# A change to a kernel

A Trainium2 kernel in Tile for eight cores. Each change is traced through the code before it is run; then its result is given, and at the end why.

## The inputs

From the reference program:

~~~python
kernel_name = 'mk_adaln_d1_jaxref_r8_ad3f20'
_drawn_inputs = setup_float32
def setup_float32(seed: int=0):
    np.random.seed(seed)
    _w = jnp.asarray
    def _L0_attn_setup():
        import jax, jax.numpy as jnp
        import numpy as np
        NUM_HEADS = 16
        LN_EPS = 1e-05
        key = jax.random.key(0)
        ks = jax.random.split(key, 5)
        B, S, E = (4, 128, 128)
        x = jax.random.normal(ks[0], (B, S, E), dtype=jnp.float32)
        Wq = jax.random.normal(ks[1], (E, E), dtype=jnp.float32) * E ** (-0.5)
        Wk = jax.random.normal(ks[2], (E, E), dtype=jnp.float32) * E ** (-0.5)
        Wv = jax.random.normal(ks[3], (E, E), dtype=jnp.float32) * E ** (-0.5)
        Wo = jax.random.normal(ks[4], (E, E), dtype=jnp.float32) * E ** (-0.5)
        gamma = jnp.ones((E,), dtype=jnp.float32)
        beta = jnp.zeros((E,), dtype=jnp.float32)
        return {'x': x, 'Wq': Wq, 'Wk': Wk, 'Wv': Wv, 'Wo': Wo, 'gamma': gamma, 'beta': beta}
    _L0_attn_in = _L0_attn_setup()
    def _L0_ffn_setup():
        import jax, jax.numpy as jnp
        import numpy as np
        E, K = (8, 2)
        key = jax.random.key(0)
        ks = jax.random.split(key, 5)
        B, S, H, I = (2, 128, 128, 512)
        scale_h = 1.0 / np.sqrt(H)
        scale_i = 1.0 / np.sqrt(I)
        return {'hidden_states': jax.random.normal(ks[0], (B, S, H), jnp.float32), 'conf_w': jax.random.normal(ks[1], (E, H), jnp.float32) * 0.1 * scale_h, 'conf_b': jnp.zeros((E,), jnp.float32), 'gate_w': jax.random.normal(ks[2], (E, I, H), jnp.float32) * scale_h, 'up_w': jax.random.normal(ks[3], (E, I, H), jnp.float32) * scale_h, 'down_w': jax.random.normal(ks[4], (E, H, I), jnp.float32) * scale_i, 'wealth': jnp.ones((E,), jnp.float32)}
    _L0_ffn_in = _L0_ffn_setup()
    _L0_c = _w((lambda *s: np.random.randn(*s).astype(np.float32) * 0.05)(8, 128))
    _L0_wmod = _w((lambda *s: np.random.randn(*s).astype(np.float32) * 0.05)(128, 6 * 128) * 128 ** (-0.5))
    _d = {'L0_attn_x': _L0_attn_in['x'], 'L0_attn_Wq': _L0_attn_in['Wq'], 'L0_attn_Wk': _L0_attn_in['Wk'], 'L0_attn_Wv': _L0_attn_in['Wv'], 'L0_attn_Wo': _L0_attn_in['Wo'], 'L0_attn_gamma': _L0_attn_in['gamma'], 'L0_attn_beta': _L0_attn_in['beta'], 'L0_ffn_conf_w': _L0_ffn_in['conf_w'], 'L0_ffn_conf_b': _L0_ffn_in['conf_b'], 'L0_ffn_gate_w': _L0_ffn_in['gate_w'], 'L0_ffn_up_w': _L0_ffn_in['up_w'], 'L0_ffn_down_w': _L0_ffn_in['down_w'], 'L0_ffn_wealth': _L0_ffn_in['wealth'], 'L0_c': _L0_c, 'L0_wmod': _L0_wmod}
    _x0 = _d['L0_attn_x']
    _d['L0_attn_x'] = jax.random.normal(jax.random.fold_in(jax.random.key(0), 1), (8, 512, 128), dtype=_x0.dtype)
    del _x0
    return _d
def setup_float32(seed=0):
    import zlib
    import numpy as np
    out = dict(_drawn_inputs(seed))
    spreads = {'L0_attn_gamma': (1.0, 0.2),
     'L0_attn_beta': (0.0, 0.33),
     'L0_ffn_conf_b': (0.0, 0.1),
     'L0_ffn_wealth': (1.0, 0.2)}
    factors = {}
    for name, (base, spread) in spreads.items():
        noise = np.random.default_rng([zlib.crc32(name.encode()), seed]).standard_normal(out[name].shape)
        drawn = base * np.exp(spread * noise) if base else spread * noise
        out[name] = jnp.asarray(drawn.astype(out[name].dtype))
    for name, factor in factors.items():
        out[name] = (out[name] * factor).astype(out[name].dtype)
    return out
def setup_inputs():
    return {k: jnp.asarray(v).astype(jnp.bfloat16) for k, v in setup_float32(0).items()}
~~~

## The kernel

This version passes the check below.

~~~python
import concourse.bass as bass
import concourse.tile as tile
from concourse import mybir
F32 = mybir.dt.float32
BF = mybir.dt.bfloat16
AF = mybir.ActivationFunctionType
OP = mybir.AluOpType
AX = mybir.AxisListType
CORES = ("core_a", "core_b", "hbm")
GROUP = [list(range(8))]
EPS = 1e-5
SCALE = 8 ** -0.5
LOW = -3.0e38
def input_shard_spec():
    return {
        "L0_attn_x": (CORES, None, None),
        "L0_c": (CORES, None),
        "L0_ffn_gate_w": (CORES, None, None),
        "L0_ffn_up_w": (CORES, None, None),
        "L0_ffn_down_w": (CORES, None, None),
    }
def kernel(tc, ins, outs):
    nc = tc.nc
    V, S, T, G = nc.vector, nc.scalar, nc.tensor, nc.gpsimd
    out = outs[0]
    x_d = ins["L0_attn_x"]
    with tc.sbuf_pool(name="cst", bufs=1) as cst, tc.sbuf_pool(name="wk", bufs=3) as wk, \
            tc.psum_pool(name="sc", bufs=2) as scp, tc.psum_pool(name="w", bufs=2) as wp, \
            tc.psum_pool(name="ms", bufs=1) as msp, tc.psum_pool(name="op", bufs=1) as opp:
        def t(shape, dt, name):
            return cst.tile(shape, dt, name=name)
        S.preload_act_table_set("exp_and_others")
        x_b = t([128, 4, 128], BF, "x_b")
        xv = x_d[0].rearrange("(t p) e -> p t e", p=128)
        nc.sync.dma_start(out=x_b[:, 0], in_=xv[:, 0])
        c_col = t([128, 1], BF, "c_col")
        nc.scalar.dma_start(out=c_col[:], in_=ins["L0_c"][:, :].rearrange("o p -> p o"))
        wmod = t([128, 768], BF, "wmod")
        nc.sync.dma_start(out=wmod[:], in_=ins["L0_wmod"][:, :])
        raw = {}
        for n in ("Wk", "Wq", "Wv"):
            raw[n] = t([128, 128], BF, "raw" + n)
            nc.sync.dma_start(out=raw[n][:], in_=ins["L0_attn_" + n][:, :])
        nc.sync.dma_start(out=x_b[:, 1:4], in_=xv[:, 1:4])
        raw["Wo"] = t([128, 128], BF, "rawWo")
        nc.sync.dma_start(out=raw["Wo"][:], in_=ins["L0_attn_Wo"][:, :])
        gam = t([128, 1], BF, "gam")
        nc.sync.dma_start(out=gam[:], in_=ins["L0_attn_gamma"][:].unsqueeze(1))
        bet = t([128, 1], BF, "bet")
        nc.sync.dma_start(out=bet[:], in_=ins["L0_attn_beta"][:].unsqueeze(1))
        ident = t([128, 128], BF, "ident")
        V.memset(ident[:], 0.0)
        G.affine_select(out=ident[:], in_=ident[:], compare_op=OP.not_equal, fill=1.0, base=0,
                        pattern=[[-1, 128]], channel_multiplier=1)
        mhalf = t([128, 4], F32, "mhalf")
        V.memset(mhalf[:], -0.5)
        m16 = t([128, 16], F32, "m16")
        V.memset(m16[:], SCALE)
        G.affine_select(out=m16[:], in_=m16[:], compare_op=OP.is_ge, fill=0.0, base=0,
                        pattern=[[-8, 16]], channel_multiplier=1)
        G.affine_select(out=m16[:], in_=m16[:], compare_op=OP.is_ge, fill=0.0, base=7,
                        pattern=[[8, 16]], channel_multiplier=-1)
        hm = t([128, 4], F32, "hm")
        V.tensor_reduce(out=hm[:], in_=m16[:].rearrange("p (j r) -> p r j", r=4), axis=AX.X, op=OP.add)
        caus = t([128, 128], BF, "caus")
        V.memset(caus[:], 1.0)
        Vp = t([128, 4, 16, 9], BF, "Vp")
        V.memset(Vp[:], 1.0)
        def rstd(rs, var, n):
            G.tensor_scalar(out=rs, in0=var, scalar1=EPS, scalar2=None, op0=OP.add)
            G.tensor_tensor(out=rs, in0=rs, in1=mhalf[:, 0:n], op=OP.pow)
        rs1 = t([128, 4], F32, "rs1")
        mv1 = t([128, 4, 2], F32, "mv1")
        st1 = t([128, 4, 6], F32, "st1")
        def stats1(lo, hi):
            for b in range(lo, hi):
                V.bn_stats(out=st1[:, b], in_=x_b[:, b])
                V.bn_aggr(out=mv1[:, b], in_=st1[:, b])
            rstd(rs1[:, lo:hi], mv1[:, lo:hi, 1], hi - lo)
        stats1(0, 1)
        mod = t([128, 6], F32, "mod")
        sil = t([128, 1], BF, "sil")
        sg = t([128, 1], F32, "sg")
        S.activation(out=sg[:], in_=c_col[:], func=AF.Tanh, scale=0.5)
        V.scalar_tensor_tensor(out=sil[:], in0=sg[:], scalar=1.0, in1=c_col[:], op0=OP.add, op1=OP.mult)
        mps = msp.tile([128, 6], F32, name="ms")
        for k in range(6):
            T.matmul(out=mps[:, k:k + 1], lhsT=wmod[:, k * 128:(k + 1) * 128], rhs=sil[:], start=True, stop=True)
        V.tensor_scalar(out=mod[:], in0=mps[:], scalar1=0.5, scalar2=None, op0=OP.mult)
        V.tensor_scalar(out=mod[:, 1:2], in0=mod[:, 1:2], scalar1=1.0, scalar2=None, op0=OP.add)
        G.affine_select(out=caus[:], in_=caus[:], compare_op=OP.is_ge, fill=0.0, base=0,
                        pattern=[[1, 128]], channel_multiplier=-1)
        ones1 = t([1, 128], BF, "ones1")
        G.memset(ones1[:], 1.0)
        top = t([128, 8], F32, "top")
        G.memset(top[:], LOW)
        cent = t([128, 128], BF, "cent")
        G.memset(cent[:], -1.0 / 128)
        G.affine_select(out=cent[:], in_=cent[:], compare_op=OP.not_equal, fill=127.0 / 128, base=0,
                        pattern=[[-1, 128]], channel_multiplier=1)
        gw = t([128, 4, 128], BF, "gw")
        nc.sync.dma_start(out=gw[:], in_=ins["L0_ffn_gate_w"][0].rearrange("(p c) h -> p c h", c=4))
        uw = t([128, 4, 128], BF, "uw")
        nc.sync.dma_start(out=uw[:], in_=ins["L0_ffn_up_w"][0].rearrange("(p c) h -> p c h", c=4))
        dw = t([128, 128, 4], BF, "dw")
        nc.sync.dma_start(out=dw[:], in_=ins["L0_ffn_down_w"][0].rearrange("h (p c) -> h p c", c=4))
        cw = t([8, 128], BF, "cw")
        nc.sync.dma_start(out=cw[:], in_=ins["L0_ffn_conf_w"][:, :])
        cb_row = t([1, 8], BF, "cb_row")
        nc.sync.dma_start(out=cb_row[:], in_=ins["L0_ffn_conf_b"][:].unsqueeze(0))
        wl = t([128, 8], BF, "wl")
        nc.sync.dma_start(out=wl[:], in_=ins["L0_ffn_wealth"][:].unsqueeze(0).broadcast_to([128, 8]))
        hT = t([128, 512], BF, "hT")
        WT = {n: t([128, 128], BF, n + "T") for n in ("Wq", "Wk", "Wv", "Wo", "Wg", "Wc")}
        QT = t([128, 512], BF, "QT")
        KT = t([128, 4, 512], BF, "KT")
        mine = t([128, 1536], BF, "mine")
        every = t([128, 8, 1536], BF, "every")
        xb = t([128, 4, 128], F32, "xb")
        x1 = t([128, 4, 128], F32, "x1")
        h2T = t([128, 512], BF, "h2T")
        hcT = t([128, 8, 512], BF, "hcT")
        cmb = t([128, 4, 8], BF, "cmb")
        cwT = t([128, 8], BF, "cwT")
        wlh = t([128, 8], F32, "wlh")
        gbb = t([128, 128], F32, "gbb")
        wps = wp.tile([128, 4, 128], BF, name="w")
        for i, n in enumerate(("Wk", "Wq", "Wv")):
            T.transpose(out=wps[:, i], in_=raw[n][:], identity=ident[:])
            S.copy(out=WT[n][:], in_=wps[:, i])
        def qkv(b):
            sl = slice(b * 128, (b + 1) * 128)
            z = wk.tile([128, 128], BF, name="z1")
            V.tensor_scalar(out=z[:], in0=x_b[:, b], scalar1=mv1[:, b, 0:1], scalar2=rs1[:, b:b + 1],
                            op0=OP.subtract, op1=OP.mult)
            zps = msp.tile([128, 128], BF, name="ms")
            T.transpose(out=zps[:], in_=z[:], identity=ident[:])
            V.tensor_scalar(out=hT[:, sl], in0=zps[:], scalar1=mod[:, 1:2], scalar2=mod[:, 0:1], op0=OP.mult, op1=OP.add)
            ps = wp.tile([128, 3, 128], F32, name="w")
            T.matmul(out=ps[:, 0], lhsT=WT["Wk"][:], rhs=hT[:, sl], start=True, stop=True)
            T.matmul(out=ps[:, 1], lhsT=WT["Wq"][:], rhs=hT[:, sl], start=True, stop=True)
            T.matmul(out=ps[:, 2], lhsT=hT[:, sl], rhs=WT["Wv"][:], start=True, stop=True)
            V.tensor_tensor(out=KT[:, :, sl], in0=ps[:, 0].unsqueeze(1).broadcast_to([128, 4, 128]),
                            in1=hm[:].unsqueeze(2).broadcast_to([128, 4, 128]), op=OP.mult)
            (S.copy if b == 0 else V.tensor_copy)(out=QT[:, sl], in_=ps[:, 1])
            V.tensor_copy(out=Vp[:, b, :, 0:8], in_=ps[:, 2].rearrange("p (d h) -> p h d", h=16))
        exps = []
        obank = opp.tile([128, 2, 256], F32, name="O")
        def attention(qb):
            O = obank[:, qb % 2, 0:144].rearrange("p (h d) -> p h d", d=9)
            order = [qb] + list(range(qb))
            for n, kb in enumerate(order):
                for hh in range(2):
                    sp = scp.tile([128, 2, 4, 128], F32, name="sc")
                    for r in range(4):
                        for jj in range(2):
                            j = 2 * hh + jj
                            T.matmul(out=sp[:, jj, r], lhsT=KT[32 * j:32 * j + 32, r, kb * 128:(kb + 1) * 128],
                                     rhs=QT[32 * j:32 * j + 32, qb * 128:(qb + 1) * 128], start=True, stop=True)
                    P = wk.tile([128, 8, 128], BF, name="P", bufs=4)
                    exps.append(S.activation(out=P[:], in_=sp[:].rearrange("p a b q -> p (a b) q"), func=AF.Exp))
                    if kb == qb:
                        if qb == 0:
                            V.tensor_tensor(out=P[:], in0=P[:], in1=caus[:].unsqueeze(1).broadcast_to([128, 8, 128]), op=OP.mult)
                        else:
                            G.affine_select(out=P[:], in_=P[:], compare_op=OP.is_ge, fill=0.0, base=0,
                                            pattern=[[0, 8], [1, 128]], channel_multiplier=-1)
                    for i in range(8):
                        h = 8 * hh + i
                        T.matmul(out=O[:, h], lhsT=P[:, i], rhs=Vp[:, kb, h], start=(n == 0 and h == 0), stop=(n == qb),
                                 skip_group_check=True)
            return O
        def soft(O):
            rec = wk.tile([128, 16], F32, name="rec")
            V.reciprocal(out=rec[:], in_=O[:, :, 8])
            a = wk.tile([128, 16, 8], BF, name="a", bufs=4)
            V.tensor_tensor(out=a[:], in0=O[:, :, 0:8], in1=rec[:].unsqueeze(2).broadcast_to([128, 16, 8]), op=OP.mult)
            return a
        def after_table(i):
            for x in exps:
                tc.add_manual_dep(i.ins, x.ins.name, mybir.DependencyInfo(mybir.DependencyClass.NoSync, mybir.DependencyReason.DATA),
                                  reason="table")
        def chain(qb, a):
            sl = slice(qb * 128, (qb + 1) * 128)
            af = a[:].rearrange("p h d -> p (h d)")
            zp2 = msp.tile([128, 128], BF, name="ms")
            T.transpose(out=zp2[:], in_=af, identity=ident[:])
            lnT = wk.tile([128, 128], BF, name="lnT")
            V.tensor_copy(out=lnT[:], in_=zp2[:])
            st2 = wk.tile([128, 6], F32, name="st2")
            V.bn_stats(out=st2[:], in_=af)
            mv2 = wk.tile([128, 2], F32, name="mv2")
            V.bn_aggr(out=mv2[:], in_=st2[:])
            rs2 = wk.tile([128, 1], F32, name="rs2")
            rstd(rs2[:], mv2[:, 1:2], 1)
            ops = msp.tile([128, 128], F32, name="ms")
            T.matmul(out=ops[:], lhsT=lnT[:], rhs=WT["Wc"][:], start=True, stop=True)
            V.scalar_tensor_tensor(out=x1[:, qb], in0=ops[:], scalar=rs2[:], in1=xb[:, qb], op0=OP.mult, op1=OP.add)
            st3 = wk.tile([128, 6], F32, name="st3")
            V.bn_stats(out=st3[:], in_=x1[:, qb])
            mv3 = wk.tile([128, 2], F32, name="mv3")
            V.bn_aggr(out=mv3[:], in_=st3[:])
            rs3 = wk.tile([128, 1], F32, name="rs3")
            rstd(rs3[:], mv3[:, 1:2], 1)
            z3 = wk.tile([128, 128], BF, name="z3")
            V.tensor_scalar(out=z3[:], in0=x1[:, qb], scalar1=mv3[:, 0:1], scalar2=rs3[:], op0=OP.subtract, op1=OP.mult)
            zp3 = msp.tile([128, 128], BF, name="ms")
            T.transpose(out=zp3[:], in_=z3[:], identity=ident[:])
            V.tensor_scalar(out=h2T[:, sl], in0=zp3[:], scalar1=mod[:, 4:5], scalar2=mod[:, 3:4],
                            op0=OP.mult, op1=OP.add)
            lps = msp.tile([128, 8], F32, name="ms")
            T.matmul(out=lps[:], lhsT=h2T[:, sl], rhs=cwT[:], start=True, stop=False)
            T.matmul(out=lps[:], lhsT=ones1[:], rhs=cb_row[:], start=False, stop=True)
            th = wk.tile([128, 8], F32, name="th")
            S.activation(out=th[:], in_=lps[:], func=AF.Tanh, scale=0.5)
            bid = wk.tile([128, 8], F32, name="bid")
            V.scalar_tensor_tensor(out=bid[:], in0=th[:], scalar=1.0, in1=wlh[:], op0=OP.add, op1=OP.mult)
            m8 = wk.tile([128, 8], F32, name="m8")
            V.max(out=m8[:], in_=bid[:])
            mid = wk.tile([128, 1], F32, name="mid")
            V.tensor_scalar(out=mid[:], in0=m8[:, 0:1], scalar1=m8[:, 1:2], scalar2=-0.5, op0=OP.add, op1=OP.mult)
            tw = wk.tile([128, 8], F32, name="tw")
            S.activation(out=tw[:], in_=bid[:], func=AF.Tanh, bias=mid[:])
            V.tensor_copy(out=top[:, 0:2], in_=m8[:, 0:2])
            rep = wk.tile([128, 8], F32, name="rep")
            V.match_replace(out=rep[:], in_to_replace=top[:], in_values=bid[:], imm_value=LOW)
            V.tensor_scalar(out=rep[:], in0=rep[:], scalar1=LOW / 2, scalar2=0.5, op0=OP.is_le, op1=OP.mult)
            V.scalar_tensor_tensor(out=cmb[:, qb], in0=tw[:], scalar=1.0, in1=rep[:], op0=OP.add, op1=OP.mult)
            for q in range(2):
                bps = msp.tile([128, 4, 128], F32, name="ms")
                for e in range(4):
                    T.matmul(out=bps[:, e], lhsT=cmb[:, qb, 4 * q + e:4 * q + e + 1].broadcast_to([128, 128]), rhs=ident[:],
                             start=True, stop=True)
                V.tensor_tensor(out=hcT[:, 4 * q:4 * q + 4, sl], in0=bps[:], in1=h2T[:, sl].unsqueeze(1).broadcast_to([128, 4, 128]),
                                op=OP.mult)
        def expert_weights():
            for i, src in enumerate((lambda c: gw[:, c, :], lambda c: uw[:, c, :], lambda c: dw[:, :, c])):
                ps = wp.tile([128, 512], BF, name="w")
                for c in range(4):
                    T.transpose(out=ps[:, c * 128:(c + 1) * 128], in_=src(c), identity=ident[:])
                V.tensor_copy(out=mine[:, i * 512:(i + 1) * 512], in_=ps[:])
            with tc.collective(replica_groups=GROUP, shared_outs=[every[:]], sems=1) as cc:
                (recv,) = cc.sems
                cc.remote_dma_broadcast_einops(every[:], mine[:], remote_sem=recv, repeat="R p f -> S p R f")
                cc.wait_inc(recv, 16, acquire=[every[:]])
        def clampgate(dst, src, n, nm):
            m = t([128, n], F32, "cg" + nm)
            s = t([128, n], F32, "cs" + nm)
            V.tensor_scalar(out=m[:], in0=src, scalar1=-1.0, scalar2=0.5, op0=OP.mult, op1=OP.max)
            V.tensor_tensor(out=m[:], in0=src, in1=m[:], op=OP.max)
            V.tensor_scalar(out=s[:], in0=src, scalar1=0.0, scalar2=0.5, op0=OP.is_ge, op1=OP.subtract)
            V.tensor_tensor(out=dst, in0=m[:], in1=s[:], op=OP.mult)
        def out_weights():
            V.tensor_scalar(out=mod[:, 4:5], in0=mod[:, 4:5], scalar1=1.0, scalar2=None, op0=OP.add)
            ga = t([128, 1], F32, "ga")
            ga2 = t([128, 1], F32, "ga2")
            V.tensor_scalar(out=ga2[:], in0=mod[:, 2:3], scalar1=2.0, scalar2=None, op0=OP.mult)
            clampgate(ga[:], ga2[:], 1, "a")
            V.tensor_scalar(out=raw["Wo"][:], in0=raw["Wo"][:], scalar1=ga[:], scalar2=None, op0=OP.mult)
            ps = wp.tile([128, 128], BF, name="w")
            T.transpose(out=ps[:], in_=raw["Wo"][:], identity=ident[:])
            V.tensor_copy(out=WT["Wo"][:], in_=ps[:])
            V.tensor_scalar(out=WT["Wg"][:], in0=WT["Wo"][:], scalar1=gam[:], scalar2=None, op0=OP.mult)
            ps = wp.tile([128, 3, 128], F32, name="w")
            T.matmul(out=ps[:, 0], lhsT=cent[:], rhs=WT["Wg"][:], start=True, stop=True)
            T.matmul(out=ps[:, 1], lhsT=bet[:].broadcast_to([128, 128]), rhs=WT["Wo"][:], start=True, stop=True)
            V.tensor_copy(out=WT["Wc"][:], in_=ps[:, 0])
            V.tensor_tensor(out=xb[:], in0=x_b[:], in1=ps[:, 1].unsqueeze(1).broadcast_to([128, 4, 128]), op=OP.add)
            cps = wp.tile([128, 8], BF, name="w")
            T.transpose(out=cps[:], in_=cw[:], identity=ident[0:8, 0:8])
            V.tensor_copy(out=cwT[:], in_=cps[:])
            V.tensor_scalar(out=wlh[:], in0=wl[:], scalar1=0.5, scalar2=None, op0=OP.mult)
        def ffn_gate():
            gps = wp.tile([128, 128], F32, name="w")
            T.matmul(out=gps[:], lhsT=sil[:].broadcast_to([128, 128]), rhs=wmod[:, 640:768], start=True, stop=True)
            clampgate(gbb[:], gps[:], 128, "b")
        qkv(0)
        O = attention(0)
        stats1(1, 4)
        qkv(1)
        a0 = soft(O)
        O = attention(1)
        out_weights()
        qkv(2)
        chain(0, a0)
        qkv(3)
        a1 = soft(O)
        O = attention(2)
        expert_weights()
        chain(1, a1)
        a2 = soft(O)
        O = attention(3)
        chain(2, a2)
        a3 = soft(O)
        ffn_gate()
        chain(3, a3)
        unit = 0
        for g in range(4):
            sl = slice(g * 128, (g + 1) * 128)
            y = obank[:, g % 2, 0:128]
            for e in range(8):
                if unit % 3 == 2:
                    gt = wp.tile([128, 4, 128], F32, name="w")[:]
                    ut = wp.tile([128, 4, 128], F32, name="w")[:]
                else:
                    gu = scp.tile([128, 2, 4, 128], F32, name="sc")
                    gt, ut = gu[:, 0], gu[:, 1]
                unit += 1
                for c in range(4):
                    T.matmul(out=gt[:, c], lhsT=every[:, e, c * 128:(c + 1) * 128], rhs=h2T[:, sl], start=True, stop=True)
                for c in range(4):
                    T.matmul(out=ut[:, c], lhsT=every[:, e, 512 + c * 128:512 + (c + 1) * 128], rhs=hcT[:, e, sl],
                             start=True, stop=True)
                sg_ = wk.tile([128, 4, 128], BF, name="sg_")
                after_table(S.activation(out=sg_[:], in_=gt, func=AF.Silu))
                hid = wk.tile([128, 4, 128], BF, name="hid")
                V.tensor_tensor(out=hid[:], in0=ut, in1=sg_[:], op=OP.mult)
                for c in range(4):
                    T.matmul(out=y, lhsT=hid[:, c], rhs=every[:, e, 1024 + c * 128:1024 + (c + 1) * 128],
                             start=(e == 0 and c == 0), stop=(e == 7 and c == 3), skip_group_check=True)
            yg = wk.tile([128, 128], F32, name="yg")
            V.tensor_tensor(out=yg[:], in0=y, in1=gbb[:], op=OP.mult)
            res = wk.tile([128, 128], BF, name="res")
            V.tensor_tensor(out=res[:], in0=yg[:], in1=x1[:, g], op=OP.add)
            allr = t([128, 8, 128], BF, "allr%d" % g)
            with tc.collective(replica_groups=GROUP, shared_outs=[allr[:]], sems=1) as cc:
                (recv2,) = cc.sems
                cc.remote_dma_broadcast_einops(allr[:], res[:], remote_sem=recv2, repeat="R p f -> S p R f")
                cc.wait_inc(recv2, 16, acquire=[allr[:]])
            nc.sync.dma_start(out=out[:, sl, :].rearrange("r p e -> p r e"), in_=allr[:])
~~~

## The check

Each version is built for the chip and then run in the instruction-level simulator with its race detector on. The run must end, and the outputs must be finite and agree with the reference within bounds. A version can fail by a data race, a semaphore race, a deadlock, NaN or inf, wrong values, a read of memory that it has not written, or a refusal by the build. The simulator fills memory that was never written with NaN and refuses most reads of bytes that still belong to an earlier tile. Tile gives a tile its slot at its first write; tiles of one tag take their slots in the order in which the code first writes them, while other ready work may be reordered; a deadlock over slots is found when the kernel is built. The race detector takes semaphore waits and drains, with what follows from them, as order. Queue order serves between TensorE's matmuls and transposes, except in the row-tile case below; on another engine it does not order a compute instruction's write after an earlier compute instruction's read, whatever the distance. It also counts as data races, when nothing orders them, two engines on one PSUM bank and 32-partition quadrant, reads included; two matmuls from different row tiles of one tiling mode into one bank and quadrant; and two Pool instructions in which different Q7 cores both read or both write the same 16 partitions, the cores being counted from each operand's start partition. A wait on an engine's compute instruction covers its earlier compute instructions. Most reads of SBUF or PSUM bytes last written under another tensor's name are refused, padding included.

## Change 1, to the kernel above

~~~diff
--- before.py
+++ after.py
@@ -29,12 +29,12 @@
             tc.psum_pool(name="ms", bufs=1) as msp, tc.psum_pool(name="op", bufs=1) as opp:
         def t(shape, dt, name):
             return cst.tile(shape, dt, name=name)
-        S.preload_act_table_set("exp_and_others")
         x_b = t([128, 4, 128], BF, "x_b")
         xv = x_d[0].rearrange("(t p) e -> p t e", p=128)
         nc.sync.dma_start(out=x_b[:, 0], in_=xv[:, 0])
         c_col = t([128, 1], BF, "c_col")
         nc.scalar.dma_start(out=c_col[:], in_=ins["L0_c"][:, :].rearrange("o p -> p o"))
+        S.preload_act_table_set("exp_and_others")
         wmod = t([128, 768], BF, "wmod")
         nc.sync.dma_start(out=wmod[:], in_=ins["L0_wmod"][:, :])
         raw = {}
@@ -48,56 +48,6 @@
         nc.sync.dma_start(out=gam[:], in_=ins["L0_attn_gamma"][:].unsqueeze(1))
         bet = t([128, 1], BF, "bet")
         nc.sync.dma_start(out=bet[:], in_=ins["L0_attn_beta"][:].unsqueeze(1))
-        ident = t([128, 128], BF, "ident")
-        V.memset(ident[:], 0.0)
-        G.affine_select(out=ident[:], in_=ident[:], compare_op=OP.not_equal, fill=1.0, base=0,
-                        pattern=[[-1, 128]], channel_multiplier=1)
-        mhalf = t([128, 4], F32, "mhalf")
-        V.memset(mhalf[:], -0.5)
-        m16 = t([128, 16], F32, "m16")
-        V.memset(m16[:], SCALE)
-        G.affine_select(out=m16[:], in_=m16[:], compare_op=OP.is_ge, fill=0.0, base=0,
-                        pattern=[[-8, 16]], channel_multiplier=1)
-        G.affine_select(out=m16[:], in_=m16[:], compare_op=OP.is_ge, fill=0.0, base=7,
-                        pattern=[[8, 16]], channel_multiplier=-1)
-        hm = t([128, 4], F32, "hm")
-        V.tensor_reduce(out=hm[:], in_=m16[:].rearrange("p (j r) -> p r j", r=4), axis=AX.X, op=OP.add)
-        caus = t([128, 128], BF, "caus")
-        V.memset(caus[:], 1.0)
-        Vp = t([128, 4, 16, 9], BF, "Vp")
-        V.memset(Vp[:], 1.0)
-        def rstd(rs, var, n):
-            G.tensor_scalar(out=rs, in0=var, scalar1=EPS, scalar2=None, op0=OP.add)
-            G.tensor_tensor(out=rs, in0=rs, in1=mhalf[:, 0:n], op=OP.pow)
-        rs1 = t([128, 4], F32, "rs1")
-        mv1 = t([128, 4, 2], F32, "mv1")
-        st1 = t([128, 4, 6], F32, "st1")
-        def stats1(lo, hi):
-            for b in range(lo, hi):
-                V.bn_stats(out=st1[:, b], in_=x_b[:, b])
-                V.bn_aggr(out=mv1[:, b], in_=st1[:, b])
-            rstd(rs1[:, lo:hi], mv1[:, lo:hi, 1], hi - lo)
-        stats1(0, 1)
-        mod = t([128, 6], F32, "mod")
-        sil = t([128, 1], BF, "sil")
-        sg = t([128, 1], F32, "sg")
-        S.activation(out=sg[:], in_=c_col[:], func=AF.Tanh, scale=0.5)
-        V.scalar_tensor_tensor(out=sil[:], in0=sg[:], scalar=1.0, in1=c_col[:], op0=OP.add, op1=OP.mult)
-        mps = msp.tile([128, 6], F32, name="ms")
-        for k in range(6):
-            T.matmul(out=mps[:, k:k + 1], lhsT=wmod[:, k * 128:(k + 1) * 128], rhs=sil[:], start=True, stop=True)
-        V.tensor_scalar(out=mod[:], in0=mps[:], scalar1=0.5, scalar2=None, op0=OP.mult)
-        V.tensor_scalar(out=mod[:, 1:2], in0=mod[:, 1:2], scalar1=1.0, scalar2=None, op0=OP.add)
-        G.affine_select(out=caus[:], in_=caus[:], compare_op=OP.is_ge, fill=0.0, base=0,
-                        pattern=[[1, 128]], channel_multiplier=-1)
-        ones1 = t([1, 128], BF, "ones1")
-        G.memset(ones1[:], 1.0)
-        top = t([128, 8], F32, "top")
-        G.memset(top[:], LOW)
-        cent = t([128, 128], BF, "cent")
-        G.memset(cent[:], -1.0 / 128)
-        G.affine_select(out=cent[:], in_=cent[:], compare_op=OP.not_equal, fill=127.0 / 128, base=0,
-                        pattern=[[-1, 128]], channel_multiplier=1)
         gw = t([128, 4, 128], BF, "gw")
         nc.sync.dma_start(out=gw[:], in_=ins["L0_ffn_gate_w"][0].rearrange("(p c) h -> p c h", c=4))
         uw = t([128, 4, 128], BF, "uw")
@@ -116,6 +66,7 @@
         KT = t([128, 4, 512], BF, "KT")
         mine = t([128, 1536], BF, "mine")
         every = t([128, 8, 1536], BF, "every")
+        bw = t([128, 128], F32, "bw")
         xb = t([128, 4, 128], F32, "xb")
         x1 = t([128, 4, 128], F32, "x1")
         h2T = t([128, 512], BF, "h2T")
@@ -124,77 +75,93 @@
         cwT = t([128, 8], BF, "cwT")
         wlh = t([128, 8], F32, "wlh")
         gbb = t([128, 128], F32, "gbb")
-        wps = wp.tile([128, 4, 128], BF, name="w")
-        for i, n in enumerate(("Wk", "Wq", "Wv")):
-            T.transpose(out=wps[:, i], in_=raw[n][:], identity=ident[:])
-            S.copy(out=WT[n][:], in_=wps[:, i])
+        mod = t([128, 6], F32, "mod")
+        ca1 = t([128, 1], F32, "ca1")
+        cb1 = t([128, 1], F32, "cb1")
+        ga = t([128, 1], F32, "ga")
+        sil = t([128, 1], BF, "sil")
+        sg = t([128, 1], F32, "sg")
+        ident = t([128, 128], BF, "ident")
+        mhalf = t([128, 4], F32, "mhalf")
+        m16 = t([128, 16], F32, "m16")
+        hm = t([128, 4], F32, "hm")
+        caus = t([128, 128], BF, "caus")
+        Vp = t([128, 4, 16, 9], BF, "Vp")
+        ones1 = t([1, 128], BF, "ones1")
+        top = t([128, 8], F32, "top")
+        cent = t([128, 128], BF, "cent")
+        rs1 = t([128, 4], F32, "rs1")
+        mv1 = t([128, 4, 2], F32, "mv1")
+        st1 = t([128, 4, 6], F32, "st1")
+        obank = opp.tile([128, 2, 256], F32, name="O")
+        def rstd(rs, var, n):
+            G.tensor_scalar(out=rs, in0=var, scalar1=EPS, scalar2=None, op0=OP.add)
+            G.tensor_tensor(out=rs, in0=rs, in1=mhalf[:, 0:n], op=OP.pow)
+        def stats1(lo, hi):
+            for b in range(lo, hi):
+                V.bn_stats(out=st1[:, b], in_=x_b[:, b])
+            for b in range(lo, hi):
+                V.bn_aggr(out=mv1[:, b], in_=st1[:, b])
+            rstd(rs1[:, lo:hi], mv1[:, lo:hi, 1], hi - lo)
+        def select(tile_, op, fill, base, pattern, cm):
+            G.affine_select(out=tile_, in_=tile_, compare_op=op, fill=fill, base=base, pattern=pattern, channel_multiplier=cm)
+        def clampgate(dst, src, n, nm):
+            m = t([128, n], F32, "cg" + nm)
+            s = t([128, n], F32, "cs" + nm)
+            V.tensor_scalar(out=m[:], in0=src, scalar1=-1.0, scalar2=0.5, op0=OP.mult, op1=OP.max)
+            V.tensor_scalar(out=s[:], in0=src, scalar1=0.0, scalar2=0.5, op0=OP.is_ge, op1=OP.subtract)
+            yield
+            V.tensor_tensor(out=m[:], in0=src, in1=m[:], op=OP.max)
+            yield
+            V.tensor_tensor(out=dst, in0=m[:], in1=s[:], op=OP.mult)
+        def tok(b):
+            return slice(b * 128, (b + 1) * 128)
         def qkv(b):
-            sl = slice(b * 128, (b + 1) * 128)
+            sl = tok(b)
             z = wk.tile([128, 128], BF, name="z1")
             V.tensor_scalar(out=z[:], in0=x_b[:, b], scalar1=mv1[:, b, 0:1], scalar2=rs1[:, b:b + 1],
                             op0=OP.subtract, op1=OP.mult)
-            zps = msp.tile([128, 128], BF, name="ms")
+            yield
+            zps = wp.tile([128, 128], BF, name="w")
             T.transpose(out=zps[:], in_=z[:], identity=ident[:])
-            V.tensor_scalar(out=hT[:, sl], in0=zps[:], scalar1=mod[:, 1:2], scalar2=mod[:, 0:1], op0=OP.mult, op1=OP.add)
+            yield
+            V.tensor_scalar(out=hT[:, sl], in0=zps[:], scalar1=ca1[:], scalar2=mod[:, 0:1], op0=OP.mult, op1=OP.add)
+            yield
             ps = wp.tile([128, 3, 128], F32, name="w")
             T.matmul(out=ps[:, 0], lhsT=WT["Wk"][:], rhs=hT[:, sl], start=True, stop=True)
             T.matmul(out=ps[:, 1], lhsT=WT["Wq"][:], rhs=hT[:, sl], start=True, stop=True)
             T.matmul(out=ps[:, 2], lhsT=hT[:, sl], rhs=WT["Wv"][:], start=True, stop=True)
+            yield
             V.tensor_tensor(out=KT[:, :, sl], in0=ps[:, 0].unsqueeze(1).broadcast_to([128, 4, 128]),
                             in1=hm[:].unsqueeze(2).broadcast_to([128, 4, 128]), op=OP.mult)
             (S.copy if b == 0 else V.tensor_copy)(out=QT[:, sl], in_=ps[:, 1])
+            yield
             V.tensor_copy(out=Vp[:, b, :, 0:8], in_=ps[:, 2].rearrange("p (d h) -> p h d", h=16))
-        exps = []
-        obank = opp.tile([128, 2, 256], F32, name="O")
-        def attention(qb):
+        def soft(qb):
             O = obank[:, qb % 2, 0:144].rearrange("p (h d) -> p h d", d=9)
-            order = [qb] + list(range(qb))
-            for n, kb in enumerate(order):
-                for hh in range(2):
-                    sp = scp.tile([128, 2, 4, 128], F32, name="sc")
-                    for r in range(4):
-                        for jj in range(2):
-                            j = 2 * hh + jj
-                            T.matmul(out=sp[:, jj, r], lhsT=KT[32 * j:32 * j + 32, r, kb * 128:(kb + 1) * 128],
-                                     rhs=QT[32 * j:32 * j + 32, qb * 128:(qb + 1) * 128], start=True, stop=True)
-                    P = wk.tile([128, 8, 128], BF, name="P", bufs=4)
-                    exps.append(S.activation(out=P[:], in_=sp[:].rearrange("p a b q -> p (a b) q"), func=AF.Exp))
-                    if kb == qb:
-                        if qb == 0:
-                            V.tensor_tensor(out=P[:], in0=P[:], in1=caus[:].unsqueeze(1).broadcast_to([128, 8, 128]), op=OP.mult)
-                        else:
-                            G.affine_select(out=P[:], in_=P[:], compare_op=OP.is_ge, fill=0.0, base=0,
-                                            pattern=[[0, 8], [1, 128]], channel_multiplier=-1)
-                    for i in range(8):
-                        h = 8 * hh + i
-                        T.matmul(out=O[:, h], lhsT=P[:, i], rhs=Vp[:, kb, h], start=(n == 0 and h == 0), stop=(n == qb),
-                                 skip_group_check=True)
-            return O
-        def soft(O):
             rec = wk.tile([128, 16], F32, name="rec")
             V.reciprocal(out=rec[:], in_=O[:, :, 8])
             a = wk.tile([128, 16, 8], BF, name="a", bufs=4)
             V.tensor_tensor(out=a[:], in0=O[:, :, 0:8], in1=rec[:].unsqueeze(2).broadcast_to([128, 16, 8]), op=OP.mult)
             return a
-        def after_table(i):
-            for x in exps:
-                tc.add_manual_dep(i.ins, x.ins.name, mybir.DependencyInfo(mybir.DependencyClass.NoSync, mybir.DependencyReason.DATA),
-                                  reason="table")
         def chain(qb, a):
-            sl = slice(qb * 128, (qb + 1) * 128)
+            sl = tok(qb)
             af = a[:].rearrange("p h d -> p (h d)")
             zp2 = msp.tile([128, 128], BF, name="ms")
             T.transpose(out=zp2[:], in_=af, identity=ident[:])
-            lnT = wk.tile([128, 128], BF, name="lnT")
-            V.tensor_copy(out=lnT[:], in_=zp2[:])
             st2 = wk.tile([128, 6], F32, name="st2")
             V.bn_stats(out=st2[:], in_=af)
             mv2 = wk.tile([128, 2], F32, name="mv2")
             V.bn_aggr(out=mv2[:], in_=st2[:])
             rs2 = wk.tile([128, 1], F32, name="rs2")
             rstd(rs2[:], mv2[:, 1:2], 1)
+            yield
+            lnT = wk.tile([128, 128], BF, name="lnT")
+            V.tensor_copy(out=lnT[:], in_=zp2[:])
+            yield
             ops = msp.tile([128, 128], F32, name="ms")
             T.matmul(out=ops[:], lhsT=lnT[:], rhs=WT["Wc"][:], start=True, stop=True)
+            yield
             V.scalar_tensor_tensor(out=x1[:, qb], in0=ops[:], scalar=rs2[:], in1=xb[:, qb], op0=OP.mult, op1=OP.add)
             st3 = wk.tile([128, 6], F32, name="st3")
             V.bn_stats(out=st3[:], in_=x1[:, qb])
@@ -202,129 +169,257 @@
             V.bn_aggr(out=mv3[:], in_=st3[:])
             rs3 = wk.tile([128, 1], F32, name="rs3")
             rstd(rs3[:], mv3[:, 1:2], 1)
+            yield
+            yield
+            yield
             z3 = wk.tile([128, 128], BF, name="z3")
             V.tensor_scalar(out=z3[:], in0=x1[:, qb], scalar1=mv3[:, 0:1], scalar2=rs3[:], op0=OP.subtract, op1=OP.mult)
+            yield
             zp3 = msp.tile([128, 128], BF, name="ms")
             T.transpose(out=zp3[:], in_=z3[:], identity=ident[:])
-            V.tensor_scalar(out=h2T[:, sl], in0=zp3[:], scalar1=mod[:, 4:5], scalar2=mod[:, 3:4],
-                            op0=OP.mult, op1=OP.add)
+            yield
+            V.tensor_scalar(out=h2T[:, sl], in0=zp3[:], scalar1=cb1[:], scalar2=mod[:, 3:4], op0=OP.mult, op1=OP.add)
+            yield
             lps = msp.tile([128, 8], F32, name="ms")
             T.matmul(out=lps[:], lhsT=h2T[:, sl], rhs=cwT[:], start=True, stop=False)
             T.matmul(out=lps[:], lhsT=ones1[:], rhs=cb_row[:], start=False, stop=True)
+            yield
             th = wk.tile([128, 8], F32, name="th")
             S.activation(out=th[:], in_=lps[:], func=AF.Tanh, scale=0.5)
+            yield
             bid = wk.tile([128, 8], F32, name="bid")
             V.scalar_tensor_tensor(out=bid[:], in0=th[:], scalar=1.0, in1=wlh[:], op0=OP.add, op1=OP.mult)
             m8 = wk.tile([128, 8], F32, name="m8")
             V.max(out=m8[:], in_=bid[:])
             mid = wk.tile([128, 1], F32, name="mid")
             V.tensor_scalar(out=mid[:], in0=m8[:, 0:1], scalar1=m8[:, 1:2], scalar2=-0.5, op0=OP.add, op1=OP.mult)
-            tw = wk.tile([128, 8], F32, name="tw")
-            S.activation(out=tw[:], in_=bid[:], func=AF.Tanh, bias=mid[:])
             V.tensor_copy(out=top[:, 0:2], in_=m8[:, 0:2])
             rep = wk.tile([128, 8], F32, name="rep")
             V.match_replace(out=rep[:], in_to_replace=top[:], in_values=bid[:], imm_value=LOW)
+            yield
+            tw = wk.tile([128, 8], F32, name="tw")
+            S.activation(out=tw[:], in_=bid[:], func=AF.Tanh, bias=mid[:])
             V.tensor_scalar(out=rep[:], in0=rep[:], scalar1=LOW / 2, scalar2=0.5, op0=OP.is_le, op1=OP.mult)
+            yield
             V.scalar_tensor_tensor(out=cmb[:, qb], in0=tw[:], scalar=1.0, in1=rep[:], op0=OP.add, op1=OP.mult)
+            yield
             for q in range(2):
                 bps = msp.tile([128, 4, 128], F32, name="ms")
                 for e in range(4):
                     T.matmul(out=bps[:, e], lhsT=cmb[:, qb, 4 * q + e:4 * q + e + 1].broadcast_to([128, 128]), rhs=ident[:],
                              start=True, stop=True)
+                yield
                 V.tensor_tensor(out=hcT[:, 4 * q:4 * q + 4, sl], in0=bps[:], in1=h2T[:, sl].unsqueeze(1).broadcast_to([128, 4, 128]),
                                 op=OP.mult)
+                yield
         def expert_weights():
             for i, src in enumerate((lambda c: gw[:, c, :], lambda c: uw[:, c, :], lambda c: dw[:, :, c])):
                 ps = wp.tile([128, 512], BF, name="w")
                 for c in range(4):
                     T.transpose(out=ps[:, c * 128:(c + 1) * 128], in_=src(c), identity=ident[:])
+                yield
                 V.tensor_copy(out=mine[:, i * 512:(i + 1) * 512], in_=ps[:])
+                yield
             with tc.collective(replica_groups=GROUP, shared_outs=[every[:]], sems=1) as cc:
                 (recv,) = cc.sems
                 cc.remote_dma_broadcast_einops(every[:], mine[:], remote_sem=recv, repeat="R p f -> S p R f")
                 cc.wait_inc(recv, 16, acquire=[every[:]])
-        def clampgate(dst, src, n, nm):
-            m = t([128, n], F32, "cg" + nm)
-            s = t([128, n], F32, "cs" + nm)
-            V.tensor_scalar(out=m[:], in0=src, scalar1=-1.0, scalar2=0.5, op0=OP.mult, op1=OP.max)
-            V.tensor_tensor(out=m[:], in0=src, in1=m[:], op=OP.max)
-            V.tensor_scalar(out=s[:], in0=src, scalar1=0.0, scalar2=0.5, op0=OP.is_ge, op1=OP.subtract)
-            V.tensor_tensor(out=dst, in0=m[:], in1=s[:], op=OP.mult)
         def out_weights():
-            V.tensor_scalar(out=mod[:, 4:5], in0=mod[:, 4:5], scalar1=1.0, scalar2=None, op0=OP.add)
-            ga = t([128, 1], F32, "ga")
             ga2 = t([128, 1], F32, "ga2")
             V.tensor_scalar(out=ga2[:], in0=mod[:, 2:3], scalar1=2.0, scalar2=None, op0=OP.mult)
-            clampgate(ga[:], ga2[:], 1, "a")
+            yield from clampgate(ga[:], ga2[:], 1, "a")
+            yield
             V.tensor_scalar(out=raw["Wo"][:], in0=raw["Wo"][:], scalar1=ga[:], scalar2=None, op0=OP.mult)
-            ps = wp.tile([128, 128], BF, name="w")
-            T.transpose(out=ps[:], in_=raw["Wo"][:], identity=ident[:])
-            V.tensor_copy(out=WT["Wo"][:], in_=ps[:])
+            yield
+            ps = wp.tile([128, 2, 128], BF, name="w")
+            T.transpose(out=ps[:, 0], in_=raw["Wo"][:], identity=ident[:])
+            T.transpose(out=ps[:, 1, 0:8], in_=cw[:], identity=ident[0:8, 0:8])
+            yield
+            V.tensor_copy(out=WT["Wo"][:], in_=ps[:, 0])
+            V.tensor_copy(out=cwT[:], in_=ps[:, 1, 0:8])
             V.tensor_scalar(out=WT["Wg"][:], in0=WT["Wo"][:], scalar1=gam[:], scalar2=None, op0=OP.mult)
+            yield
             ps = wp.tile([128, 3, 128], F32, name="w")
             T.matmul(out=ps[:, 0], lhsT=cent[:], rhs=WT["Wg"][:], start=True, stop=True)
             T.matmul(out=ps[:, 1], lhsT=bet[:].broadcast_to([128, 128]), rhs=WT["Wo"][:], start=True, stop=True)
+            T.matmul(out=ps[:, 2], lhsT=sil[:].broadcast_to([128, 128]), rhs=wmod[:, 640:768], start=True, stop=True)
+            yield
             V.tensor_copy(out=WT["Wc"][:], in_=ps[:, 0])
-            V.tensor_tensor(out=xb[:], in0=x_b[:], in1=ps[:, 1].unsqueeze(1).broadcast_to([128, 4, 128]), op=OP.add)
-            cps = wp.tile([128, 8], BF, name="w")
-            T.transpose(out=cps[:], in_=cw[:], identity=ident[0:8, 0:8])
-            V.tensor_copy(out=cwT[:], in_=cps[:])
+            V.tensor_copy(out=bw[:], in_=ps[:, 1])
+            G.tensor_tensor(out=xb[:], in0=x_b[:], in1=bw[:].unsqueeze(1).broadcast_to([128, 4, 128]), op=OP.add)
+            V.tensor_copy(out=gbb[:], in_=ps[:, 2])
             V.tensor_scalar(out=wlh[:], in0=wl[:], scalar1=0.5, scalar2=None, op0=OP.mult)
         def ffn_gate():
-            gps = wp.tile([128, 128], F32, name="w")
-            T.matmul(out=gps[:], lhsT=sil[:].broadcast_to([128, 128]), rhs=wmod[:, 640:768], start=True, stop=True)
-            clampgate(gbb[:], gps[:], 128, "b")
-        qkv(0)
-        O = attention(0)
-        stats1(1, 4)
-        qkv(1)
-        a0 = soft(O)
-        O = attention(1)
-        out_weights()
-        qkv(2)
-        chain(0, a0)
-        qkv(3)
-        a1 = soft(O)
-        O = attention(2)
-        expert_weights()
-        chain(1, a1)
-        a2 = soft(O)
-        O = attention(3)
-        chain(2, a2)
-        a3 = soft(O)
-        ffn_gate()
-        chain(3, a3)
-        unit = 0
-        for g in range(4):
-            sl = slice(g * 128, (g + 1) * 128)
+            yield from clampgate(gbb[:], gbb[:], 128, "b")
+        queue = []
+        def tick():
+            for gen in queue[:2]:
+                if next(gen, "end") == "end":
+                    queue.remove(gen)
+        def finish(gen):
+            for _ in gen:
+                pass
+        units = [(qb, kb, hh) for qb in range(4) for kb in [qb] + list(range(qb)) for hh in range(2)]
+        scores, probs, souts = {}, {}, {}
+        def score(k):
+            if k >= len(units):
+                return
+            qb, kb, hh = units[k]
+            sp = scores[k] = scp.tile([128, 2, 4, 128], F32, name="sc")
+            for r in range(4):
+                for jj in range(2):
+                    j = 2 * hh + jj
+                    T.matmul(out=sp[:, jj, r], lhsT=KT[32 * j:32 * j + 32, r, tok(kb)], rhs=QT[32 * j:32 * j + 32, tok(qb)],
+                             start=True, stop=True)
+        def expo(k):
+            qb, kb, hh = units[k]
+            P = probs[k] = wk.tile([128, 8, 128], BF, name="P", bufs=5)
+            S.activation(out=P[:], in_=scores[k][:].rearrange("p a b q -> p (a b) q"), func=AF.Exp)
+            if kb == qb:
+                if qb == 0:
+                    V.tensor_tensor(out=P[:], in0=P[:], in1=caus[:].unsqueeze(1).broadcast_to([128, 8, 128]), op=OP.mult)
+                else:
+                    select(P[:], OP.is_ge, 0.0, 0, [[0, 8], [1, 128]], -1)
+        def pv(k, half):
+            if k < 0 or k >= len(units):
+                return
+            qb, kb, hh = units[k]
+            O = obank[:, qb % 2, 0:144].rearrange("p (h d) -> p h d", d=9)
+            first = kb == qb and hh == 0
+            last = (k + 1 == len(units) or units[k + 1][0] != qb)
+            for i in range(4 * half, 4 * half + 4):
+                h = 8 * hh + i
+                T.matmul(out=O[:, h], lhsT=probs[k][:, i], rhs=Vp[:, kb, h], start=(first and i == 0), stop=last,
+                         skip_group_check=True)
+            if last and half == 1:
+                souts[qb] = soft(qb)
+                queue.append(chain(qb, souts[qb]))
+        hids, ffns = {}, {}
+        def gateup(k):
+            if k >= 32:
+                return
+            g, e = divmod(k, 8)
+            if k % 3 == 0:
+                gt, ut = (wp.tile([128, 4, 128], F32, name="w")[:] for _ in range(2))
+            else:
+                gu = scp.tile([128, 2, 4, 128], F32, name="sc")
+                gt, ut = gu[:, 0], gu[:, 1]
+            ffns[k] = (gt, ut)
+            for c in range(4):
+                T.matmul(out=gt[:, c], lhsT=every[:, e, c * 128:(c + 1) * 128], rhs=h2T[:, tok(g)], start=True, stop=True)
+            for c in range(4):
+                T.matmul(out=ut[:, c], lhsT=every[:, e, 512 + c * 128:512 + (c + 1) * 128], rhs=hcT[:, e, tok(g)],
+                         start=True, stop=True)
+        def hidden(k):
+            if k >= 32:
+                return
+            gt, ut = ffns[k]
+            sg_ = wk.tile([128, 4, 128], BF, name="sg_")
+            S.activation(out=sg_[:], in_=gt, func=AF.Silu)
+            hid = hids[k] = wk.tile([128, 4, 128], BF, name="hid")
+            V.tensor_tensor(out=hid[:], in0=ut, in1=sg_[:], op=OP.mult)
+        def down(k):
+            if k < 0:
+                return
+            g, e = divmod(k, 8)
             y = obank[:, g % 2, 0:128]
-            for e in range(8):
-                if unit % 3 == 2:
-                    gt = wp.tile([128, 4, 128], F32, name="w")[:]
-                    ut = wp.tile([128, 4, 128], F32, name="w")[:]
+            for c in range(4):
+                T.matmul(out=y, lhsT=hids[k][:, c], rhs=every[:, e, 1024 + c * 128:1024 + (c + 1) * 128],
+                         start=(e == 0 and c == 0), stop=(e == 7 and c == 3), skip_group_check=True)
+            if e == 7:
+                yg = wk.tile([128, 128], F32, name="yg")
+                V.tensor_tensor(out=yg[:], in0=y, in1=gbb[:], op=OP.mult)
+                res = wk.tile([128, 128], BF, name="res")
+                V.tensor_tensor(out=res[:], in0=yg[:], in1=x1[:, g], op=OP.add)
+                allr = t([128, 8, 128], BF, "allr%d" % g)
+                with tc.collective(replica_groups=GROUP, shared_outs=[allr[:]], sems=1) as cc:
+                    (recv2,) = cc.sems
+                    cc.remote_dma_broadcast_einops(allr[:], res[:], remote_sem=recv2, repeat="R p f -> S p R f")
+                    cc.wait_inc(recv2, 16, acquire=[allr[:]])
+                nc.sync.dma_start(out=out[:, tok(g), :].rearrange("r p e -> p r e"), in_=allr[:])
+        E = mybir.EngineType
+        with tc.manual_schedule(engines={E.PE, E.Activation, E.DVE, E.Pool}):
+            V.memset(ident[:], 0.0)
+            V.memset(m16[:], SCALE)
+            V.memset(mhalf[:], -0.5)
+            V.memset(caus[:], 1.0)
+            select(ident[:], OP.not_equal, 1.0, 0, [[-1, 128]], 1)
+            select(m16[:], OP.is_ge, 0.0, 0, [[-8, 16]], 1)
+            select(m16[:], OP.is_ge, 0.0, 7, [[8, 16]], -1)
+            select(caus[:], OP.is_ge, 0.0, 0, [[1, 128]], -1)
+            G.memset(ones1[:], 1.0)
+            G.memset(top[:], LOW)
+            G.memset(cent[:], -1.0 / 128)
+            V.memset(Vp[:], 1.0)
+            V.tensor_reduce(out=hm[:], in_=m16[:].rearrange("p (j r) -> p r j", r=4), axis=AX.X, op=OP.add)
+            stats1(0, 1)
+            select(cent[:], OP.not_equal, 127.0 / 128, 0, [[-1, 128]], 1)
+            S.activation(out=sg[:], in_=c_col[:], func=AF.Tanh, scale=0.5)
+            V.scalar_tensor_tensor(out=sil[:], in0=sg[:], scalar=1.0, in1=c_col[:], op0=OP.add, op1=OP.mult)
+            mps = msp.tile([128, 6], F32, name="ms")
+            for k in range(6):
+                T.matmul(out=mps[:, k:k + 1], lhsT=wmod[:, k * 128:(k + 1) * 128], rhs=sil[:], start=True, stop=True)
+            first = qkv(0)
+            next(first)
+            V.tensor_scalar(out=ca1[:], in0=mps[:, 1:2], scalar1=0.5, scalar2=1.0, op0=OP.mult, op1=OP.add)
+            V.tensor_scalar(out=mod[:], in0=mps[:], scalar1=0.5, scalar2=None, op0=OP.mult)
+            V.tensor_scalar(out=cb1[:], in0=mps[:, 4:5], scalar1=0.5, scalar2=1.0, op0=OP.mult, op1=OP.add)
+            wps = msp.tile([128, 4, 128], BF, name="ms")
+            for i, n in enumerate(("Wk", "Wq")):
+                T.transpose(out=wps[:, i], in_=raw[n][:], identity=ident[:])
+                S.copy(out=WT[n][:], in_=wps[:, i])
+            next(first)
+            T.transpose(out=wps[:, 2], in_=raw["Wv"][:], identity=ident[:])
+            S.copy(out=WT["Wv"][:], in_=wps[:, 2])
+            next(first)
+            next(first)
+            stats1(1, 4)
+            next(first)
+            score(0)
+            score(1)
+            finish(first)
+            second = qkv(1)
+            next(second)
+            next(second)
+            expo(0)
+            next(second)
+            next(second)
+            next(second)
+            expo(1)
+            finish(second)
+            score(2)
+            pv(0, 0)
+            pv(0, 1)
+            pv(1, 0)
+            queue += [out_weights(), qkv(2), expert_weights(), qkv(3)]
+            pv(1, 1)
+            for k in range(2, len(units)):
+                n = len(units) - 1
+                if k + 1 < len(units):
+                    score(k + 1)
                 else:
-                    gu = scp.tile([128, 2, 4, 128], F32, name="sc")
-                    gt, ut = gu[:, 0], gu[:, 1]
-                unit += 1
-                for c in range(4):
-                    T.matmul(out=gt[:, c], lhsT=every[:, e, c * 128:(c + 1) * 128], rhs=h2T[:, sl], start=True, stop=True)
-                for c in range(4):
-                    T.matmul(out=ut[:, c], lhsT=every[:, e, 512 + c * 128:512 + (c + 1) * 128], rhs=hcT[:, e, sl],
-                             start=True, stop=True)
-                sg_ = wk.tile([128, 4, 128], BF, name="sg_")
-                after_table(S.activation(out=sg_[:], in_=gt, func=AF.Silu))
-                hid = wk.tile([128, 4, 128], BF, name="hid")
-                V.tensor_tensor(out=hid[:], in0=ut, in1=sg_[:], op=OP.mult)
-                for c in range(4):
-                    T.matmul(out=y, lhsT=hid[:, c], rhs=every[:, e, 1024 + c * 128:1024 + (c + 1) * 128],
-                             start=(e == 0 and c == 0), stop=(e == 7 and c == 3), skip_group_check=True)
-            yg = wk.tile([128, 128], F32, name="yg")
-            V.tensor_tensor(out=yg[:], in0=y, in1=gbb[:], op=OP.mult)
-            res = wk.tile([128, 128], BF, name="res")
-            V.tensor_tensor(out=res[:], in0=yg[:], in1=x1[:, g], op=OP.add)
-            allr = t([128, 8, 128], BF, "allr%d" % g)
-            with tc.collective(replica_groups=GROUP, shared_outs=[allr[:]], sems=1) as cc:
-                (recv2,) = cc.sems
-                cc.remote_dma_broadcast_einops(allr[:], res[:], remote_sem=recv2, repeat="R p f -> S p R f")
-                cc.wait_inc(recv2, 16, acquire=[allr[:]])
-            nc.sync.dma_start(out=out[:, sl, :].rearrange("r p e -> p r e"), in_=allr[:])
+                    gateup(0)
+                expo(k)
+                tick()
+                if k >= 4:
+                    pv(k - 2, 0)
+                    tick()
+                    pv(k - 2, 1)
+                tick()
+            pv(n - 1, 0)
+            pv(n - 1, 1)
+            hidden(0)
+            gateup(1)
+            pv(n, 0)
+            pv(n, 1)
+            queue.append(ffn_gate())
+            hidden(1)
+            tick()
+            gateup(2)
+            for k in range(0, 32):
+                hidden(k + 2)
+                tick()
+                down(k)
+                tick()
+                gateup(k + 3)
+                tick()
~~~

### Trace

1. Hunks in order.
 - `S.preload_act_table_set` moves below the `c_col` DMA.
 - The prologue of memsets, selects, `stats1(0, 1)`, `sil` and `mps` moves into a `tc.manual_schedule` block over PE, Activation, DVE and Pool.
 - New tiles are `bw`, `ca1` and `cb1`. `ga` and `obank` move earlier.
 - `qkv`, `chain`, `expert_weights`, `out_weights` and `clampgate` become generators. `zps` moves from tag `ms` to `w`, and the weight-transpose `wps` from `w` to `ms`.
 - `P` goes to 5 bufs, `after_table` goes, and `xb` is added on Pool.
 - Attention becomes `units`, `score`, `expo`, `pv` and `tick`. The FFN becomes `gateup`, `hidden` and `down`.

2. PSUM space: sc has 2 slots of 4096 B (4 banks), w has 2 banks, ms 1, O 1. The sum is 8 banks. SBUF grows by about 2.5 KiB on a total far below the limit.

3. Prologue order.
 - DVE: memsets, `Vp`, `hm` (needs the Pool `m16` selects), then `stats1(0, 1)`.
 - Pool: the selects and memsets precede `rstd`, which needs `bn_aggr`. `hm` needs only selects placed ahead of `rstd`, so no cycle forms.
 - `mps` is read for `ca1`, `mod` and `cb1` before `wps` takes the single ms slot.
 - `ca1` is 0.5·mps1+1, the old `mod[:,1]` after its increment. `cb1` likewise equals the old incremented `mod[:,4]`. Values agree.

4. `first`, by its nexts: z; zps; hT; three matmuls; KT and QT; then `finish` writes Vp. `score(0)` and `score(1)` come after KT and QT are written. `second` finishes before `score(2)`, which needs block 1. `pv(0, 0)` follows both Vp copies. Each first read follows its writer.

5. Does `score(6)`, the first use of block 2, come after `qkv(2)`? Units per qb are 2, 4, 6 and 8, 20 in all.
 - Ticks: two each at k=2 and 3, three for each later k. `score(6)` is issued at k=5, after 7 ticks.
 - `queue[:2]` is `out_weights` and `qkv(2)`. The latter needs 6 nexts and ends at tick 6.
 - `out_weights` needs 8 and ends at tick 8. `expert_weights` runs ticks 7 to 13. `qkv(3)` runs ticks 9 to 14, inside k=7, while `score(12)` is at k=11.
 All operands are written in time.

6. Tag w, two slots, by tick: 2 zps, read at 3; 4 ps, read at 5 and 6; 5 Wo transposes, read at 6; 7 matmul tile and expert tile, both read at 8; 9 expert, read at 10; 10 zps, read at 11 after the tick-11 expert tile is written into the slot freed at 10; 12 ps, read at 13 and 14. At most two live at once, and `gateup(0)` at k=19 finds both free.

7. Tag sc: `score(k+1)` needs the exponential of unit k-1, issued in the previous trip, or before the loop for k=2. `P` of unit k needs `pv(k-5)`, issued at trip k-3. At the end `gateup(1)` takes the slot of unit 18 and `gateup(2)` that of unit 19, after their `expo`. The tag closes without a later-issued reader.

8. Tag ms has one slot, and two chains can be live. Can they lock?
 - `chain(0)` has 19 segments, at ticks 14 to 32. `chain(1)` is appended after tick 15 by `pv(5, 1)` and runs ticks 16 to 34.
 - At tick 16 chain 0 writes `ops`, then chain 1 transposes into `zp2`. The reader of `ops` (`x1`, DVE) is issued at tick 17, so PE blocks until a later DVE instruction. DVE has only chain 1's `bn_stats` and `bn_aggr` in between, on `a`, already produced. `x1` needs `ops`, `rs2` and `xb`, all earlier, so it proceeds and frees the slot.
 - At tick 23 `lps` of chain 0 blocks `zp3` of chain 1. The reader `th` is on Activation at tick 24, and only `pv(8, 0)` lies between.
 - At tick 30 the second `bps` of chain 0 blocks the first of chain 1. The reader `hcT` at tick 31 is chain 0's and precedes chain 1's work in that tick.
 No engine in front of a freeing read depends on PE work behind the blocked write. How the builder represents this wait inside `manual_schedule` is not printed.

9. Later chains: `chain(2)` is appended after tick 33 and runs ticks 34 to 52, overlapping only chain 1's empty last segment. `chain(3)` starts after the loop.

10. Accumulation: `start=(first and i == 0)` is true only at half 0 of the diagonal hh=0 unit, head 0. PSUM's page in the Trainium skill says such a matmul clears the written bits of the whole 2 KiB bank on the quadrants written, and data stays. The other heads then overwrite first and add later. The other half of `obank` holds a finished sum at that point. Heads 0 to 7 no longer get `stop` on their last matmul; the same page says the last flag has no effect, and `skip_group_check=True` stays. `soft` reads and the next `pv` writes share a bank, but Tile's tracker orders same-bank pairs of a tensor.

11. Row tiles in `score`: `jj` picks the bank and `j = 2 * hh + jj` the row tile, so each bank receives one row tile per unit. Slot reuse comes two units later with the same hh, and after an exponential. No collision there.

12. FFN pipeline: `hidden(0)` and `hidden(1)` precede the loop, and trip k does `hidden(k+2)`, `down(k)`, `gateup(k+3)`.
 - `gateup(3)` reuses the w pair read by `hidden(0)`. `gateup(4)` reuses the sc slot of 1, and `gateup(5)` that of 2, read at trip 0.
 - `hid` with 3 bufs: `hidden(k+2)` replaces unit k-1, used by `down(k-1)`. Trip 29 does `hidden(31)`, and `gateup(32)` returns.
 - `gateup(16)` comes at trip 13 with chain 2 done. `gateup(24)` is at trip 21; chain 3 has had its 19 ticks by trip 6.
 - `ffn_gate` needs 3 ticks, so `gbb` is ready before `down(7)`. In place, `clampgate` reads `src` for m and s before the last multiply.

13. `G.tensor_tensor` on `xb` reads only SBUF: `x_b` and `bw`, the latter copied from PSUM by DVE, so the Pool rule against PSUM holds. `cwT`, `wlh` and `WT["Wc"]` are written by tick 8, before chain 0 at 14.

14. Dropping `after_table` affects only the mixing of Exp and Silu. By the ScalarE page of the Trainium skill the compiler back end puts a table load before every activation needing one, so this costs time rather than values.

15. Weighing: no operand is read before its writer, and all slot waits resolve. The riskiest access is chain 1's write into the sole ms slot while chain 0's tile awaits its reader. It is closed by `for gen in queue[:2]`, which advances chain 0's reader first. The forecast is a pass, with residual risk in how `manual_schedule` treats slots and collectives.

Verdict before the run: it passes the check (chance of passing: 77 in 100).

### Result

The version passed the check.

## Why change 1 passed

A near version deadlocked:

~~~text
concourse.bass_interp.DeadlockException: Deadlock detected!
Tile ms_220 (needed by I-221, InstMatmult from kernel.py::368) is waiting for a slot of tag 'ms' (without tag= or offset=, a tile's tag is its name) of pool 'ms' (bufs=1); all of that tag's slots are held by ms_209.
If the tiles on a line above must be live at the same time, raise bufs= for their tag or give some of them another tag.
Core 0, ins I-222, InstTensorCopy from kernel.py::369 deadlocked waiting for instruction I-221, InstMatmult from kernel.py::368 to complete in instruction I-222
[cut]
~~~

From that version to this one:

~~~diff
--- before.py
+++ after.py
@@ -364,4 +364,5 @@
             V.tensor_scalar(out=ca1[:], in0=mps[:, 1:2], scalar1=0.5, scalar2=1.0, op0=OP.mult, op1=OP.add)
             V.tensor_scalar(out=mod[:], in0=mps[:], scalar1=0.5, scalar2=None, op0=OP.mult)
+            V.tensor_scalar(out=cb1[:], in0=mps[:, 4:5], scalar1=0.5, scalar2=1.0, op0=OP.mult, op1=OP.add)
             wps = msp.tile([128, 4, 128], BF, name="ms")
             for i, n in enumerate(("Wk", "Wq")):
@@ -378,5 +379,4 @@
             score(1)
             finish(first)
-            V.tensor_scalar(out=cb1[:], in0=mps[:, 4:5], scalar1=0.5, scalar2=1.0, op0=OP.mult, op1=OP.add)
             second = qkv(1)
             next(second)
~~~

Tag `ms` has one slot, and inside `tc.manual_schedule` the engines keep the order in which the code writes their instructions, as the one moved line below bears out for DVE. The tightest place is the prologue. `mps` holds the slot until its last reader, and `wps = msp.tile([128, 4, 128], BF, name="ms")` is first written by the `Wk` transpose. All three readers of `mps` (`ca1`, `mod`, `cb1`) stand before that line, so the slot comes free and PE can go on.

The near version moved only the `cb1` line below `finish(first)`. Its message says that the matmult I-221 needs ms_220 while ms_209 holds the only slot, and that the tensor copy I-222 waits for I-221. The first hunk numbers the `ca1` line 364, so in the near version line 368 is the `T.transpose` into `wps` and line 369 its `S.copy`. Hence ms_220 is `wps`, I-221 is its first write, the `Wk` transpose, and ms_209 is `mps`, the only earlier tile of the tag. The slot could then be freed only after `cb1` on DVE, which stood behind `hT` (needs `zps`, transposed on PE after the `Wk` and `Wq` transposes) and behind `KT` (needs `WT["Wk"]`). PE waited for DVE and DVE for PE.

The later sharing of `ms` by two chains holds because `for gen in queue[:2]` advances the older chain first, so the pending reader is issued ahead of the younger chain's work in that tick.

The trace in hindsight. Step 3 decided it: "`mps` is read for `ca1`, `mod` and `cb1` before `wps` takes the single ms slot".

False: step 7, "`P` of unit k needs `pv(k-5)`, issued at trip k-3"; `pv(k - 2, 0)` puts it at trip k-3 only from k=7, and for k=5 and 6 units 0 and 1 are issued before the loop.

False too: step 3, "the selects and memsets precede `rstd`". The select on `cent` is written after `stats1(0, 1)` and so follows its `rstd` on Pool; `hm` does not need it, so the step's conclusion that no cycle forms stands.

Step 14 says the load "costs time rather than values"; the run does not time it.

The pass settles step 8's doubt, that two chains on one `ms` slot build and run under `manual_schedule` in the simulator; no run on a chip is given. Step 15 named the chains as riskiest, while the near version broke at the prologue slot that step 3 had closed.

To carry over. When a change fixes the issue order of several engines and a PSUM tag has one slot, check that every reader of the old tile is issued before any instruction on its engine that depends on work queued behind the new tile's first write.
